# A change to a kernel

A Trainium2 kernel in raw Bass. Each change is traced through the code before it is run; then its result is given, and at the end why.

## The inputs

From the reference program:

~~~python
kernel_name = 'mk_conv_seq_d1_conv_nchw512_r2_6f6ea7'
_drawn_inputs = setup_inputs
def setup_inputs(seed: int=0):
    np.random.seed(seed)
    _w = jnp.asarray
    def _rec_inputs():
        import jax
        import jax.numpy as jnp
        _gk = jax.random.key(seed)
        x = 7.22e-05 + 1 * jax.random.normal(jax.random.fold_in(_gk, 1), (4, 256, 32, 32), jnp.float32)
        return x
    x = _rec_inputs()
    def _L0_conv_setup():
        import jax, jax.numpy as jnp
        import numpy as np
        N_HEADS = 4
        N_GROUPS = 32
        EPS = 1e-05
        def _group_norm(x, w, b):
            bsz, c, h, wd = x.shape
            xg = x.reshape(bsz, N_GROUPS, c // N_GROUPS, h, wd)
            mean = xg.mean(axis=(2, 3, 4), keepdims=True)
            var = xg.var(axis=(2, 3, 4), keepdims=True)
            xg = (xg - mean) * jax.lax.rsqrt(var + EPS)
            x = xg.reshape(bsz, c, h, wd)
            return x * w[None, :, None, None] + b[None, :, None, None]
        def _conv1x1(x, w, b):
            return jnp.einsum('bchw,oc->bohw', x, w) + b[None, :, None, None]
        key = jax.random.key(seed)
        ks = jax.random.split(key, 6)
        c = 256
        x = jax.random.normal(ks[0], (4, c, 32, 32), dtype=jnp.float32)
        s = 1.0 / np.sqrt(c)
        wq = jax.random.normal(ks[1], (c, c), dtype=jnp.float32) * s
        wk = jax.random.normal(ks[2], (c, c), dtype=jnp.float32) * s
        wv = jax.random.normal(ks[3], (c, c), dtype=jnp.float32) * s
        wp = jax.random.normal(ks[4], (c, c), dtype=jnp.float32) * s
        zeros = jnp.zeros((c,), dtype=jnp.float32)
        return {'x': x, 'gn_w': jnp.ones((c,), dtype=jnp.float32), 'gn_b': zeros, 'wq': wq, 'bq': zeros, 'wk': wk, 'bk': zeros, 'wv': wv, 'bv': zeros, 'wp': wp, 'bp': zeros}
    _L0_conv_all = _L0_conv_setup()
    _L0_conv_in = {k: v for k, v in _L0_conv_all.items() if k in ('gn_w', 'gn_b', 'wq', 'bq', 'wk', 'bk', 'wv', 'bv', 'wp', 'bp')}
    del _L0_conv_all
    return {'x': x, 'L0_conv_gn_w': _L0_conv_in['gn_w'], 'L0_conv_gn_b': _L0_conv_in['gn_b'], 'L0_conv_wq': _L0_conv_in['wq'], 'L0_conv_bq': _L0_conv_in['bq'], 'L0_conv_wk': _L0_conv_in['wk'], 'L0_conv_bk': _L0_conv_in['bk'], 'L0_conv_wv': _L0_conv_in['wv'], 'L0_conv_bv': _L0_conv_in['bv'], 'L0_conv_wp': _L0_conv_in['wp'], 'L0_conv_bp': _L0_conv_in['bp']}
def setup_inputs(seed=0):
    import zlib
    import numpy as np
    out = dict(_drawn_inputs(seed))
    spreads = {'L0_conv_gn_w': (1.0, 0.2),
     'L0_conv_gn_b': (0.0, 0.1),
     'L0_conv_bq': (0.0, 0.8),
     'L0_conv_bk': (0.0, 0.8),
     'L0_conv_bv': (0.0, 0.1),
     'L0_conv_bp': (0.0, 0.1)}
    factors = {}
    for name, (base, spread) in spreads.items():
        noise = np.random.default_rng([zlib.crc32(name.encode()), seed]).standard_normal(out[name].shape)
        drawn = base * np.exp(spread * noise) if base else spread * noise
        out[name] = jnp.asarray(drawn.astype(out[name].dtype))
    for name, factor in factors.items():
        out[name] = (out[name] * factor).astype(out[name].dtype)
    return out
~~~

## The kernel

This version passes the check below.

~~~python
from contextlib import ExitStack
import concourse.bass as bass
from concourse import mybir
F32 = mybir.dt.float32
F16 = mybir.dt.float16
ALU = mybir.AluOpType
ACT = mybir.ActivationFunctionType
AX = mybir.AxisListType
def attention_block(nc, x, gn_w, gn_b, wq, bq, wk, bk, wv, bv, wp, bp, out):
    B, C, IH, IW = x.shape
    HW = IH * IW
    P = 128
    HEADS = 4
    D = C // HEADS
    GROUP = C // 32
    CT = C // P
    NK = HW // P
    HALF = HW // 2
    QT = HALF // P
    UNITS = HEADS * 2
    SPU = 4
    CPS = NK // SPU
    SLOTS = UNITS * SPU
    TOTAL = B * SLOTS
    LAG = 4
    TAIL = LAG + 9
    MX_AHEAD = 6
    MXJ = 2 * QT + 1
    PR = 8
    PV = D + 1
    EPS = 1e-5
    Z_SCALE = 512.0
    W_SCALE = 1024.0
    QKV_SCALE = 32.0
    M_SCALE = QKV_SCALE * QKV_SCALE
    O_SCALE = 128.0
    P_LOG = 8.317766166719343
    SM_SCALE = D ** -0.5
    x_v = x.rearrange("b (t p) h w -> b p t (h w)", p=P)
    out_v = out.rearrange("b (t p) h w -> b p t (h w)", p=P)
    JOBS = {0: ("k", 1, 1, 0), 2: ("q", 1, 1, 0), 4: ("v", 1, 0, 0), 5: ("mean", 0, 0, 1), 6: ("o", 1, 1, -1),
            8: ("v", 1, 1, 0), 9: ("var", 0, 0, 1), 10: ("y", 0, 0, -1), 12: ("y", 1, 0, -1), 13: ("o", 0, 0, 0),
            14: ("y", 0, 1, -1), 16: ("k", 0, 0, 1), 17: ("y", 1, 1, -1), 18: ("k", 0, 1, 1), 20: ("q", 0, 0, 1),
            21: ("o", 0, 1, 0), 23: ("q", 0, 1, 1), 24: ("v", 0, 0, 1), 26: ("v", 0, 1, 1), 28: ("k", 1, 0, 1),
            29: ("o", 1, 0, 0), 30: ("q", 1, 0, 1)}
    TAIL_JOBS = {0: ("y", 0, 0, -1), 2: ("y", 1, 0, -1), 4: ("o", 1, 1, -1), 5: ("y", 0, 1, -1), 6: ("y", 1, 1, -1)}
    FIRST_JOBS = [("k", 0, 0), ("k", 0, 1), ("q", 0, 0), ("q", 0, 1), ("k", 1, 0), ("q", 1, 0),
                  ("v", 0, 0), ("v", 0, 1)]
    LONG = ("k", "q", "v", "y")
    ctx = ExitStack()
    with ctx:
        def sb(name, shape, dt=F32):
            return ctx.enter_context(nc.sbuf_tensor(name, shape, dt))
        def sem(name):
            return ctx.enter_context(nc.semaphore(name))
        ident = sb("ident", [P, P])
        group_avg = sb("group_avg", [P, P])
        w_in = {n: sb(f"w_in_{n}", [P, CT, C]) for n in "kqvp"}
        wT = {n: sb(f"wT_{n}", [P, CT, C]) for n in "kqvp"}
        w_sc = {n: sb(f"w_sc_{n}", [P, CT, C]) for n in "kqvp"}
        w_hi = {n: sb(f"w_hi_{n}", [P, CT, C], F16) for n in "kqvp"}
        w_lo = {n: sb(f"w_lo_{n}", [P, CT, C], F16) for n in "kqvp"}
        vec_rows = sb("vec_rows", [6 * CT, P])
        vec_cols = sb("vec_cols", [P, 6 * CT])
        vec = {n: vec_cols[:, CT * m:CT * (m + 1)] for m, n in enumerate(("gn_w", "gn_b", "k", "q", "v", "p"))}
        gam_sc = sb("gam_sc", [P, CT])
        w_gnb = sb("w_gnb", [P, 3, CT])
        bias = {n: sb(f"bias_{n}", [P, CT]) for n in "kqvp"}
        bias_s = {n: sb(f"bias_s_{n}", [P, CT]) for n in "kq"}
        wp_bv = sb("wp_bv", [P, CT])
        xin = sb("xin", [P, CT, HW])
        bn = sb("bn", [P, CT, 2, 6])
        mv = sb("mv", [P, CT, 2])
        gmean = sb("gmean", [P, CT])
        dev = sb("dev", [P, CT])
        dev2 = sb("dev2", [P, CT])
        gvar = sb("gvar", [P, CT])
        veps = sb("veps", [P, CT])
        expo = sb("expo", [P, CT])
        eps = sb("eps", [P, CT])
        first_use = sb("first_use", [P, CT])
        rstd = sb("rstd", [P, CT])
        z_a = sb("z_a", [P, CT])
        z_hi = sb("z_hi", [P, CT, HW], F16)
        z_lo = sb("z_lo", [P, CT, HW], F16)
        e32 = {n: sb(f"e32_{n}", [P, 2, HALF]) for n in "kq"}
        kq_hi = {n: sb(f"st_hi_{n}", [P, HW], F16) for n in "kq"}
        kq_lo = {n: sb(f"st_lo_{n}", [P, HW], F16) for n in "kq"}
        k_both = sb("k_both", [P, HEADS, HW], F16)
        q_twice = sb("q_twice", [P, HEADS, HW], F16)
        k_one = sb("k_one", [D + 1, HEADS, HW], F16)
        q_max = sb("q_max", [D + 1, HEADS, HW], F16)
        v_hi = sb("v_hi", [P, CT, NK, 2, PV], F16)
        v_lo = sb("v_lo", [P, CT, NK, 2, D], F16)
        mx8 = sb("mx8", [P, 2, QT, 2])
        mx4 = sb("mx4", [P, 2, QT])
        shift_row = sb("shift_row", [QT, 2, P], F16)
        p32 = sb("p32", [P, SPU, CPS * HALF])
        p_hi = sb("p_hi", [P, PR, CPS, HALF], F16)
        p_lo = sb("p_lo", [P, PR, CPS, HALF], F16)
        rden = sb("rden", [P, 2, QT])
        o32 = sb("o32", [P, 2, QT, P])
        oT_hi = sb("oT_hi", [P, CT, HW], F16)
        oT_lo = sb("oT_lo", [P, CT, HW], F16)
        y32 = sb("y32", [P, CT, HW])
        xres = sb("xres", [P, CT, HW])
        def pb(name, n=1):
            return ctx.enter_context(nc.psum_tensor(name, [P, 512 * n], F32))
        st = [pb("st0", 2), pb("st1", 2)]
        mxb = [pb("mx0"), pb("mx1")]
        pv = pb("pv")
        gen = pb("gen")
        weight_banks = [st[0][:, 0:512], st[0][:, 512:1024], st[1][:, 0:512], mxb[0]]
        first_banks = [st[0][:, 0:512], st[0][:, 512:1024], st[1][:, 0:512], st[1][:, 512:1024],
                       st[0][:, 0:512], st[0][:, 512:1024], st[1][:, 0:512], st[1][:, 512:1024]]
        pv_v = pv[:, 0:QT * PV].rearrange("p (t n) -> p t n", n=PV)
        s_w = {n: sem(f"s_w_{n}") for n in "kqvp"}
        s_vec = sem("s_vec")
        s_xin = [sem(f"s_xin{t}") for t in range(CT)]
        s_xres = sem("s_xres")
        s_const = sem("s_const")
        s_cfill = sem("s_cfill")
        s_vecT = sem("s_vecT")
        s_cols = sem("s_cols")
        s_wT = sem("s_wT")
        s_gam = sem("s_gam")
        s_wraw = sem("s_wraw")
        s_wsc = sem("s_wsc")
        s_whi = sem("s_whi")
        s_wlo = sem("s_wlo")
        s_gnb = sem("s_gnb")
        s_gnb_v = sem("s_gnb_v")
        s_bias = sem("s_bias")
        s_wpbv = sem("s_wpbv")
        s_mv = sem("s_mv")
        s_gmean = sem("s_gmean")
        s_dev = sem("s_dev")
        s_gvar = sem("s_gvar")
        s_za = sem("s_za")
        s_z32 = sem("s_z32")
        s_zhi = sem("s_zhi")
        s_zlo = [sem(f"s_zlo{t}") for t in range(CT)]
        s_gen_full = sem("s_gen_full")
        s_e32 = {n: sem(f"s_e32_{n}") for n in "kq"}
        s_hi = {n: sem(f"s_hi_{n}") for n in "kqvo"}
        s_lo = {n: sem(f"s_lo_{n}") for n in "kqvo"}
        s_dup = {n: sem(f"s_dup_{n}") for n in "kq"}
        s_first = {n: [sem(f"s_first_{n}{h}") for h in range(2)] for n in "kq"}
        s_first_low = {n: sem(f"s_first_low_{n}") for n in "kq"}
        s_mx_full = sem("s_mx_full")
        s_mx_free = sem("s_mx_free")
        s_shift = sem("s_shift")
        s_shift_dma = sem("s_shift_dma")
        s_st = sem("s_st")
        s_exp = sem("s_exp")
        s_phi = sem("s_phi")
        s_plo_dve = sem("s_plo_dve")
        s_plo_pool = sem("s_plo_pool")
        s_pv = sem("s_pv")
        s_o32 = sem("s_o32")
        s_y = sem("s_y")
        s_yx = sem("s_yx")
        s_out = sem("s_out")
        s_ones = sem("s_ones")
        block = ctx.enter_context(nc.Block())
        def wait(eng, s, v):
            if v > 0:
                eng.wait_ge(s, v)
        def place(G):
            return divmod(G, SLOTS)
        def job_at(G):
            b, g = place(G)
            table = JOBS if b < B else TAIL_JOBS
            if G < 0 or g not in table:
                return None
            kind, i, j, rel = table[g]
            return (kind, i, j, b + rel) if 0 <= b + rel < B else None
        def tail_bank(G):
            return st[0][:, 0:512] if G == TOTAL + max(TAIL_JOBS) else gen
        def nth(i, j, b):
            return 4 * b + 2 * i + j
        def slot_of(G):
            return G if 0 <= G < TOTAL else None
        def maxima_at(G):
            U, n = divmod(G + MX_AHEAD, SPU)
            return (U, 2 * n) if U < B * UNITS else None
        def shift_at(G):
            return (G + 2) // SPU if G % SPU == 2 and (G + 2) // SPU < B * UNITS else None
        def long_at(G):
            todo = job_at(G)
            return todo is not None and todo[0] in LONG
        def unit(U):
            b, u = divmod(U, UNITS)
            return b, 2 * (u // 4) + u % 2, (u // 2) % 2
        def lo_on_dve(G):
            return G % SPU == 1
        def dve_lows(G):
            return sum(lo_on_dve(n) for n in range(G + 1))
        def wait_p_lo(eng, G):
            if lo_on_dve(G):
                wait(eng, s_plo_dve, dve_lows(G))
            else:
                wait(eng, s_plo_pool, G + 1 - dve_lows(G))
        def halves(j):
            return slice(j * HALF, (j + 1) * HALF)
        def v_rows(tile, i, j):
            return tile[:, i, 4 * j:4 * j + 4, :, 0:D].rearrange("p c h d -> p (c h) d")
        def p_of(tile, G):
            return tile[:, G % SPU, :].rearrange("p (c n) -> p c n", n=HALF)
        @block.sync
        def _(sp):
            for t in range(CT):
                sp.dma_start(xin[:, t, :], x_v[0, :, t, :]).then_inc(s_xin[t], 16)
            for n, w in (("v", wv), ("p", wp)):
                sp.dma_start(w_in[n][:, :, :], w.rearrange("(t p) c -> p t c", p=P)).then_inc(s_w[n], 16)
            def load_next(b, t):
                wait(sp, s_zlo[t], b)
                sp.dma_start(xin[:, t, :], x_v[b, :, t, :]).then_inc(s_xin[t], 16)
            def dup(n, p, b, h, signal):
                wait(sp, (s_lo if n == "k" else s_hi)[n], nth(p, 1, b) + 1)
                top, second = (k_both, kq_lo[n]) if n == "k" else (q_twice, kq_hi[n])
                rows = slice(h * D, (h + 1) * D)
                sp.dma_start(top[0:D, 2 * p + h, :], kq_hi[n][rows, :]).then_inc(signal, 16)
                sp.dma_start(top[D:P, 2 * p + h, :], second[rows, :]).then_inc(signal, 16)
            def dup_low(n, p, b, signal):
                wait(sp, s_lo[n], nth(p, 1, b) + 1)
                dst, src = (k_one, kq_hi[n]) if n == "k" else (q_max, kq_lo[n])
                for h in range(2):
                    sp.dma_start(dst[0:D, 2 * p + h, :], src[h * D:(h + 1) * D, :]).then_inc(signal, 16)
            def dup_all(n, p, b):
                for h in range(2):
                    dup(n, p, b, h, s_dup[n])
                dup_low(n, p, b, s_dup[n])
            def shift_to_row(U):
                _, head, half = unit(U)
                wait(sp, s_mx_free, MXJ * (U + 1))
                sp.dma_start(q_max[D:D + 1, head, halves(half)], shift_row[:, U % 2, :]).then_inc(s_shift_dma, 16)
            def store(b, j):
                for i in range(CT):
                    wait(sp, s_yx, 4 * b + 2 * j + i + 1)
                    sp.dma_start(out_v[b, :, i, halves(j)], y32[:, i, halves(j)]).then_inc(s_out, 16)
            def slot(G):
                b, g = place(G)
                U = shift_at(G)
                if U is not None:
                    shift_to_row(U)
                if g == 2 and b < B:
                    dup_all("k", 1, b)
                if g == 4 and b < B:
                    dup_all("q", 1, b)
                if b > 0 and g == (14 if b < B else 3):
                    store(b - 1, 0)
                if b > 0 and g == (19 if b < B else 7):
                    store(b - 1, 1)
                if g in (16, 17) and b + 2 < B:
                    load_next(b + 2, g - 16)
                if g == 23 and b < B:
                    wait(sp, s_yx, 4 * b)
                    sp.dma_start(xres[:, :, :], x_v[b]).then_inc(s_xres, 16)
                if g == 20 and b + 1 < B:
                    dup_all("k", 0, b + 1)
                if g == 25 and b + 1 < B:
                    dup_all("q", 0, b + 1)
            for n in "kq":
                for h in range(2):
                    dup(n, 0, 0, h, s_first[n][h])
            for n in "kq":
                dup_low(n, 0, 0, s_first_low[n])
            for t in range(CT):
                load_next(1, t)
            for n in "kq":
                for signal in (*s_first[n], s_first_low[n]):
                    sp.wait_ge(signal, 16 * 2)
                sp.sem_inc(s_dup[n], 16 * 6)
            shift_to_row(0)
            for G in range(TOTAL + TAIL):
                slot(G)
            sp.wait_ge(s_out, 16 * 4 * B)
        @block.tensor
        def _(pe):
            held = []
            def bank_empty():
                if not held:
                    return
                kind, i, j, b = held.pop()
                if kind in "kq":
                    wait(pe, s_e32[kind], nth(i, j, b) + 1)
                elif kind in "vo":
                    wait(pe, s_lo[kind], nth(i, j, b) + 1)
                elif kind == "y":
                    wait(pe, s_y, 4 * b + i + 2 * j + 1)
                else:
                    wait(pe, {"mean": s_gmean, "var": s_gvar, "gnb": s_gnb, "gnb_v": s_gnb_v, "wpbv": s_wpbv}[kind], b + 1)
            def parts(dst, lhs, rhs, first=True):
                for t in range(CT):
                    (lh, ll), (rh, rl) = lhs(t), rhs(t)
                    for n, (a, c) in enumerate(((lh, rh), (lh, rl), (ll, rh))):
                        yield nc.tensor.matmul(dst, a, c, start=first and t == 0 and n == 0,
                                               stop=t == CT - 1 and n == 2, skip_group_check=True)
            def job(kind, i, j, b, bank=gen):
                if kind in "kqv":
                    for t in range(CT):
                        wait(pe, s_zlo[t], b + 1)
                if kind == "mean":
                    wait(pe, s_mv, b + 1)
                if kind == "var":
                    wait(pe, s_dev, b + 1)
                if kind == "o":
                    wait(pe, s_o32, UNITS * b + 4 * i + 2 * j + 2)
                if kind == "y":
                    wait(pe, s_lo["o"], nth(1, j, b) + 1)
                if bank is gen:
                    bank_empty()
                half = halves(j)
                o = slice(i * P, (i + 1) * P)
                if kind in "kq":
                    for mm in parts(bank[:, :], lambda t: (w_hi[kind][:, t, o], w_lo[kind][:, t, o]),
                                    lambda t: (z_hi[:, t, half], z_lo[:, t, half])):
                        last = mm
                if kind == "v":
                    for c in range(4):
                        k = slice((4 * j + c) * P, (4 * j + c + 1) * P)
                        for mm in parts(bank[:, c * P:(c + 1) * P], lambda t: (z_hi[:, t, k], z_lo[:, t, k]),
                                        lambda t: (w_hi["v"][:, t, o], w_lo["v"][:, t, o]), first=c == 0):
                            last = mm
                if kind == "y":
                    for mm in parts(bank[:, :], lambda t: (w_hi["p"][:, t, o], w_lo["p"][:, t, o]),
                                    lambda t: (oT_hi[:, t, half], oT_lo[:, t, half])):
                        last = mm
                if kind == "o":
                    for q in range(QT):
                        last = nc.tensor.transpose(bank[:, q * P:(q + 1) * P], o32[:, j, q, :], ident[:, :])
                if kind == "mean":
                    last = nc.tensor.matmul(bank[:, 0:CT], group_avg[:, :], mv[:, :, 0], start=True, stop=True)
                if kind == "var":
                    last = nc.tensor.matmul(bank[:, 0:CT], group_avg[:, :], dev2[:, :], start=True, stop=True)
                last.then_inc(s_gen_full, 1)
                if bank is gen:
                    held.append((kind, i, j, b))
            def maximum(U, j):
                _, head, half = unit(U)
                wait(pe, s_mx_free, MXJ * U + j - 1)
                q = half * HALF + (j // 2) * P
                nc.tensor.matmul(mxb[(MXJ * U + j) % 2][:, :], q_twice[:, head, q:q + P],
                                 k_both[:, head, (j % 2) * 512:(j % 2 + 1) * 512],
                                 start=True, stop=True).then_inc(s_mx_full, 1)
            def shift_transpose(U):
                n = MXJ * U + MXJ - 1
                wait(pe, s_mx_free, n - 1)
                wait(pe, s_shift, U + 1)
                nc.tensor.transpose(mxb[n % 2][0:QT, 0:P], mx4[:, U % 2, :], ident[:, :]).then_inc(s_mx_full, 1)
            def scores(G):
                U, s = divmod(G, SPU)
                _, head, half = unit(U)
                q = halves(half)
                if s == 0:
                    wait(pe, s_shift_dma, 16 * (U + 1))
                wait(pe, s_exp, G - 1)
                for c in range(CPS):
                    k = slice((CPS * s + c) * P, (CPS * s + c + 1) * P)
                    dst = st[G % 2][:, c * HALF:(c + 1) * HALF]
                    nc.tensor.matmul(dst, k_both[:, head, k], q_twice[:, head, q], start=True, stop=False)
                    last = nc.tensor.matmul(dst, k_one[:, head, k], q_max[:, head, q], start=False, stop=True)
                last.then_inc(s_st, 1)
            def weigh(G):
                U, s = divmod(G, SPU)
                b, head, _ = unit(U)
                wait(pe, s_phi, G + 1)
                wait_p_lo(pe, G)
                if s == 0:
                    wait(pe, s_o32, U)
                    if U % 4 == 0:
                        wait(pe, s_lo["v"], U // 2 + 2)
                for c in range(CPS):
                    k = CPS * s + c
                    vh, vl = v_hi[:, head // 2, k, head % 2, :], v_lo[:, head // 2, k, head % 2, :]
                    for q in range(QT):
                        qs = slice(q * P, (q + 1) * P)
                        hi, lo = p_hi[:, G % PR, c, qs], p_lo[:, G % PR, c, qs]
                        nc.tensor.matmul(pv_v[:, q, :], hi, vh, start=k == 0 and q == 0,
                                         stop=False, skip_group_check=True)
                        nc.tensor.matmul(pv_v[:, q, 0:D], hi, vl, start=False, stop=False, skip_group_check=True)
                        last = nc.tensor.matmul(pv_v[:, q, :], lo, vh, start=False,
                                                stop=k == NK - 1, skip_group_check=True)
                last.then_inc(s_pv, 1)
            def slot(G):
                if G < TOTAL:
                    scores(G)
                done, top, todo, old = shift_at(G), maxima_at(G), job_at(G), slot_of(G - LAG)
                early = done is not None and long_at(G)
                if early:
                    job(*todo)
                if done is not None:
                    shift_transpose(done)
                if top:
                    U, n = top
                    if n == 0 and U % 4 == 0:
                        for kind in "kq":
                            wait(pe, s_dup[kind], 16 * 6 * (U // 4 + 1))
                    maximum(U, n)
                if todo and not early:
                    job(*todo, tail_bank(G))
                if early and old is not None:
                    weigh(old)
                if top:
                    maximum(U, n + 1)
                if old is not None and not early:
                    weigh(old)
            def transpose_weights(m, n):
                pe.wait_ge(s_w[n], 16)
                for t in range(CT):
                    for o in range(CT):
                        last = nc.tensor.transpose(weight_banks[m][:, t * C + o * P:t * C + (o + 1) * P],
                                                   w_in[n][:, o, t * P:(t + 1) * P], ident[:, :])
                last.then_inc(s_wT, 1)
            def times_column(matrices, signal):
                bank_empty()
                for m, (n, column) in enumerate(matrices):
                    for o in range(CT):
                        for t in range(CT):
                            last = nc.tensor.matmul(gen[:, m * CT + o:m * CT + o + 1],
                                                    wT[n][:, t, o * P:(o + 1) * P], column[:, t:t + 1],
                                                    start=m == o == t == 0, stop=t == CT - 1, skip_group_check=True)
                last.then_inc(s_gen_full, 1)
                held.append((signal, 0, 0, 0))
            pe.wait_ge(s_const, 2)
            pe.wait_ge(s_vec, 16 * 6)
            nc.tensor.transpose(pv[:, 0:6 * CT], vec_rows[:, :], ident[0:6 * CT, 0:6 * CT]).then_inc(s_vecT, 1)
            job("mean", 0, 0, 0)
            transpose_weights(0, "k")
            job("var", 0, 0, 0)
            transpose_weights(1, "q")
            transpose_weights(2, "v")
            pe.wait_ge(s_wraw, 2)
            pe.wait_ge(s_cols, 1)
            times_column([("k", vec["gn_b"]), ("q", vec["gn_b"])], "gnb")
            transpose_weights(3, "p")
            for n, ((kind, i, j), bank) in enumerate(zip(FIRST_JOBS, first_banks)):
                pe.wait_ge(s_wlo, {"k": 1, "q": 2, "v": 3}[kind])
                if n < 3:
                    pe.wait_ge(s_wraw, max(n + 1, 2))
                    pe.wait_ge(s_wsc, (n + 1) * CT)
                if n >= 4:
                    pe.wait_ge(s_e32["k" if n < 6 else "q"], n % 2 + 1)
                job(kind, i, j, 0, bank)
            times_column([("v", vec["gn_b"])], "gnb_v")
            for n in "kq":
                pe.wait_ge(s_first[n][0], 16 * 2)
            pe.wait_ge(s_wraw, 4)
            pe.wait_ge(s_wsc, 4 * CT)
            for j in range(MXJ - 1):
                maximum(0, j)
            pe.wait_ge(s_bias, 3)
            times_column([("p", bias["v"])], "wpbv")
            shift_transpose(0)
            for n in "kq":
                pe.wait_ge(s_first[n][1], 16 * 2)
            for j in range(4):
                maximum(1, j)
            pe.wait_ge(s_e32["k"], 3)
            pe.wait_ge(s_e32["q"], 3)
            pe.wait_ge(s_lo["v"], 2)
            for n in "kq":
                pe.wait_ge(s_first_low[n], 16 * 2)
            pe.wait_ge(s_ones, 2)
            for G in range(TOTAL + TAIL):
                slot(G)
        @block.scalar
        def _(act):
            filled = [0]
            for m, a in enumerate((gn_w, gn_b, bk, bq, bv, bp)):
                act.dma_start(vec_rows[CT * m:CT * (m + 1), :], a.rearrange("(t p) -> t p", p=P)).then_inc(s_vec, 16)
            for n, w in (("k", wk), ("q", wq)):
                act.dma_start(w_in[n][:, :, :], w.rearrange("(t p) c -> p t c", p=P)).then_inc(s_w[n], 16)
            act.wait_ge(s_const, 2)
            nc.scalar.activation(first_use[:, :], eps[:, :], ACT.Exp)
            def bank_full():
                filled[0] += 1
                act.wait_ge(s_gen_full, filled[0])
            def job(kind, i, j, b, bank=gen):
                bank_full()
                if kind in "kq":
                    wait(act, s_lo[kind], nth(i, j, b) - 1)
                    nc.scalar.activation(e32[kind][:, j, :], bank[:, :], ACT.Identity, bias=bias_s[kind][:, i:i + 1],
                                         scale=QKV_SCALE / (Z_SCALE * W_SCALE)).then_inc(s_e32[kind], 1)
                if kind == "v":
                    nc.scalar.activation(v_rows(v_hi, i, j), bank[:, :].rearrange("p (n d) -> p n d", d=D), ACT.Copy,
                                         scale=QKV_SCALE / (Z_SCALE * W_SCALE)).then_inc(s_hi["v"], 1)
                if kind == "o":
                    nc.scalar.activation(oT_hi[:, i, halves(j)], bank[:, :], ACT.Copy, scale=O_SCALE)\
                      .then_inc(s_hi["o"], 1)
                if kind == "y":
                    act.wait_ge(s_bias, 4)
                    wait(act, s_out, 64 * b)
                    nc.scalar.activation(y32[:, i, halves(j)], bank[:, :], ACT.Identity,
                                         bias=bias["p"][:, i:i + 1], scale=1.0 / (O_SCALE * W_SCALE)).then_inc(s_y, 1)
                if kind == "mean":
                    nc.scalar.activation(gmean[:, :], bank[:, 0:CT], ACT.Copy).then_inc(s_gmean, 1)
                if kind == "var":
                    nc.scalar.activation(gvar[:, :], bank[:, 0:CT], ACT.Copy).then_inc(s_gvar, 1)
            def exponent(G):
                wait(act, s_st, G + 1)
                if G >= SPU:
                    wait_p_lo(act, G - SPU)
                nc.scalar.activation(p32[:, G % SPU, :], st[G % 2][:, :], ACT.Exp, scale=SM_SCALE / M_SCALE)\
                  .then_inc(s_exp, 1)
            def p_high(G):
                wait(act, s_exp, G + 1)
                wait(act, s_pv, G + 1 - PR)
                nc.scalar.activation(p_hi[:, G % PR, :, :], p_of(p32, G), ACT.Copy).then_inc(s_phi, 1)
            def slot(G):
                b, g = place(G)
                if G < TOTAL:
                    exponent(G)
                if slot_of(G - 1) is not None:
                    p_high(G - 1)
                todo = job_at(G)
                if todo:
                    job(*todo, tail_bank(G))
                if g in (12, 13) and b + 1 < B:
                    z_high(b + 1, g - 12)
            def z_high(b, t):
                wait(act, s_z32, CT * b + t + 1)
                nc.scalar.activation(z_hi[:, t, :], xin[:, t, :], ACT.Copy).then_inc(s_zhi, 1)
            def from_bank(dst, signal):
                bank_full()
                nc.scalar.activation(dst, gen[:, 0:dst.free_size()], ACT.Copy).then_inc(signal, 1)
            def raw_weights(m, n):
                act.wait_ge(s_wT, m + 1)
                nc.scalar.activation(wT[n][:, :, :], weight_banks[m][:, :].rearrange("p (t o) -> p t o", t=CT),
                                     ACT.Copy).then_inc(s_wraw, 1)
            def split_weights(m, n):
                for t in range(CT):
                    scale = W_SCALE if n == "p" else gam_sc[:, t:t + 1]
                    nc.scalar.activation(w_sc[n][:, t, :], weight_banks[m][:, t * C:(t + 1) * C], ACT.Copy,
                                         scale=scale).then_inc(s_wsc, 1)
                act.wait_ge(s_wsc, CT * (m + 1))
                nc.scalar.activation(w_hi[n][:, :, :], w_sc[n][:, :, :], ACT.Copy).then_inc(s_whi, 1)
            job("mean", 0, 0, 0)
            raw_weights(0, "k")
            job("var", 0, 0, 0)
            raw_weights(1, "q")
            act.wait_ge(s_gam, 1)
            split_weights(0, "k")
            z_high(0, 0)
            z_high(0, 1)
            from_bank(w_gnb[:, 0:2, :].rearrange("p n o -> p (n o)"), s_gnb)
            split_weights(1, "q")
            raw_weights(2, "v")
            split_weights(2, "v")
            raw_weights(3, "p")
            act.wait_ge(s_bias, 2)
            for (kind, i, j), bank in zip(FIRST_JOBS, first_banks):
                job(kind, i, j, 0, bank)
            from_bank(w_gnb[:, 2, :], s_gnb_v)
            split_weights(3, "p")
            from_bank(wp_bv[:, :], s_wpbv)
            for G in range(TOTAL + TAIL):
                slot(G)
        @block.vector
        def _(dve):
            def then(ins):
                dve.drain()
            def row_max(U, j):
                wait(dve, s_mx_full, MXJ * U + j + 1)
                nc.vector.reduce_max(mx8[:, U % 2, j // 2, j % 2:j % 2 + 1], mxb[(MXJ * U + j) % 2][:, :], AX.X)\
                  .then_inc(s_mx_free, 1)
            def join_max(U):
                wait(dve, s_mx_free, MXJ * U + 2 * QT)
                nc.vector.tensor_tensor(mx4[:, U % 2, :], mx8[:, U % 2, :, 0], mx8[:, U % 2, :, 1], ALU.max)\
                  .then_inc(s_shift, 1)
            def row_out(U):
                n = MXJ * U + MXJ - 1
                wait(dve, s_mx_full, n + 1)
                wait(dve, s_shift_dma, 16 * (U - 1))
                nc.vector.tensor_scalar(shift_row[:, U % 2, :], mxb[n % 2][0:QT, 0:P], -1.0 / M_SCALE,
                                        P_LOG / SM_SCALE, ALU.mult, ALU.add).then_inc(s_mx_free, 1)
            def low(kind, i, j, b):
                wait(dve, s_hi[kind], nth(i, j, b) + 1)
                if kind in "kq":
                    half = halves(j)
                    nc.vector.tensor_tensor(kq_lo[kind][:, half], e32[kind][:, j, :], kq_hi[kind][:, half],
                                            ALU.subtract).then_inc(s_lo[kind], 1)
                    return
                if kind == "v":
                    hi, lo, scale = v_rows(v_hi, i, j), v_rows(v_lo, i, j), QKV_SCALE / (Z_SCALE * W_SCALE)
                    full = low_bank[0][:, :].rearrange("p (n d) -> p n d", d=D)
                else:
                    hi, lo, scale = oT_hi[:, i, halves(j)], oT_lo[:, i, halves(j)], O_SCALE
                    full = low_bank[0][:, :]
                nc.vector.scalar_tensor_tensor(out=lo, in0=full, scalar=scale, in1=hi, op0=ALU.mult,
                                               op1=ALU.subtract).then_inc(s_lo[kind], 1)
            low_bank = [gen]
            def p_low(G):
                wait(dve, s_phi, G + 1)
                nc.vector.tensor_tensor(p_lo[:, G % PR, :, :], p_of(p32, G), p_hi[:, G % PR, :, :], ALU.subtract)\
                  .then_inc(s_plo_dve, 1)
            def normalise(U):
                _, head, half = unit(U)
                wait(dve, s_pv, SPU * (U + 1))
                then(nc.vector.reciprocal(rden[:, U % 2, :], pv_v[:, :, D]))
                nc.vector.tensor_tensor(o32[:, half, :, (U % 2) * D:(U % 2 + 1) * D], pv_v[:, :, 0:D],
                                        rden[:, U % 2, :].unsqueeze(2).to_broadcast([P, QT, D]), ALU.mult)\
                  .then_inc(s_o32, 1)
            def channel_stats(b, t):
                wait(dve, s_xin[t], 16 * (b + 1))
                for n in range(2):
                    then(nc.vector.bn_stats(bn[:, t, n, :], xin[:, t, n * 512:(n + 1) * 512]))
                ins = nc.vector.bn_aggr(mv[:, t, :], bn[:, t, :, :].rearrange("p n s -> p (n s)"))
                if t == CT - 1:
                    ins.then_inc(s_mv, 1)
            def about_group_mean(b):
                wait(dve, s_gmean, b + 1)
                wait(dve, s_mv, b + 1)
                then(nc.vector.tensor_tensor(dev[:, :], mv[:, :, 0], gmean[:, :], ALU.subtract))
                then(nc.vector.tensor_tensor(dev[:, :], dev[:, :], dev[:, :], ALU.mult))
                nc.vector.tensor_tensor(dev2[:, :], dev[:, :], mv[:, :, 1], ALU.add).then_inc(s_dev, 1)
            def z_of(b, t):
                wait(dve, s_za, b + 1)
                nc.vector.tensor_scalar(xin[:, t, :], xin[:, t, :], gmean[:, t:t + 1], z_a[:, t:t + 1],
                                        ALU.subtract, ALU.mult).then_inc(s_z32, 1)
            def z_low(b):
                wait(dve, s_zhi, CT * (b + 1))
                nc.vector.tensor_tensor(z_lo[:, CT - 1, :], xin[:, CT - 1, :], z_hi[:, CT - 1, :], ALU.subtract)\
                  .then_inc(s_zlo[CT - 1], 1)
            def residual(i, j, b):
                wait(dve, s_y, 4 * b + i + 2 * j + 1)
                wait(dve, s_xres, 16 * (b + 1))
                nc.vector.tensor_tensor(y32[:, i, halves(j)], y32[:, i, halves(j)], xres[:, i, halves(j)], ALU.add)\
                  .then_inc(s_yx, 1)
            def slot(G):
                b, g = place(G)
                s = G % SPU
                old = slot_of(G - LAG - 1)
                if old is not None and old % SPU == SPU - 1:
                    normalise(old // SPU)
                done, top = shift_at(G), maxima_at(G)
                early = done is not None and long_at(G)
                U, n = top or (None, None)
                todo = job_at(G - 1)
                if early and todo and todo[0] in "kqvo":
                    low(*todo)
                if done is not None:
                    row_out(done)
                if top:
                    row_max(U, n)
                if not early and todo and todo[0] in "kqvo":
                    low(*todo)
                if todo and todo[0] == "y" and G > TOTAL:
                    residual(*todo[1:])
                if top:
                    row_max(U, n + 1)
                if slot_of(G - 2) is not None and lo_on_dve(G - 2):
                    p_low(G - 2)
                if top and n == 2 * QT - 2:
                    join_max(U)
                if b + 1 < B:
                    if g in (0, 2):
                        channel_stats(b + 1, g // 2)
                    if g == 6:
                        about_group_mean(b + 1)
                    if g in (11, 12):
                        z_of(b + 1, g - 11)
                    if g == 14:
                        z_low(b + 1)
            nc.vector.memset(v_hi[:, :, :, :, D], QKV_SCALE).then_inc(s_ones, 1)
            for t in range(CT):
                channel_stats(0, t)
            dve.wait_ge(s_vecT, 1)
            nc.vector.tensor_copy(vec_cols[:, :], pv[:, 0:6 * CT]).then_inc(s_cols, 1)
            dve.wait_ge(s_cols, 1)
            nc.vector.tensor_scalar(gam_sc[:, :], vec["gn_w"], W_SCALE, None, ALU.mult).then_inc(s_gam, 1)
            about_group_mean(0)
            for t in range(CT):
                z_of(0, t)
            z_low(0)
            dve.wait_ge(s_gnb, 1)
            for m, n in enumerate("kq"):
                then(nc.vector.tensor_tensor(bias[n][:, :], w_gnb[:, m, :], vec[n], ALU.add))
                nc.vector.tensor_scalar(bias_s[n][:, :], bias[n][:, :], QKV_SCALE, None, ALU.mult)\
                  .then_inc(s_bias, 1)
            for kind, i, j in FIRST_JOBS[:4]:
                low(kind, i, j, 0)
            dve.wait_ge(s_gnb_v, 1)
            nc.vector.tensor_tensor(bias["v"][:, :], w_gnb[:, 2, :], vec["v"], ALU.add).then_inc(s_bias, 1)
            for j in range(MXJ - 1):
                row_max(0, j)
            join_max(0)
            row_out(0)
            for j in range(4):
                row_max(1, j)
            for (kind, i, j), bank in zip(FIRST_JOBS[4:], first_banks[4:]):
                low_bank[0] = bank
                low(kind, i, j, 0)
            low_bank[0] = gen
            dve.wait_ge(s_wpbv, 1)
            nc.vector.tensor_tensor(bias["p"][:, :], wp_bv[:, :], vec["p"], ALU.add).then_inc(s_bias, 1)
            for G in range(TOTAL + TAIL):
                slot(G)
        @block.gpsimd
        def _(pool):
            def then(ins):
                pool.drain()
            def norm_factors(b):
                wait(pool, s_gvar, b + 1)
                then(nc.gpsimd.tensor_tensor(veps[:, :], gvar[:, :], eps[:, :], ALU.add))
                then(nc.gpsimd.tensor_tensor(rstd[:, :], veps[:, :], expo[:, :], ALU.pow))
                then(nc.gpsimd.tensor_tensor(z_a[:, :], rstd[:, :], rstd[:, :], ALU.mult))
                then(nc.gpsimd.tensor_tensor(z_a[:, :], z_a[:, :], veps[:, :], ALU.mult))
                then(nc.gpsimd.tensor_scalar(z_a[:, :], z_a[:, :], -0.5 * Z_SCALE, 1.5 * Z_SCALE, ALU.mult, ALU.add))
                nc.gpsimd.tensor_tensor(z_a[:, :], z_a[:, :], rstd[:, :], ALU.mult).then_inc(s_za, 1)
            def z_low(b):
                wait(pool, s_zhi, CT * b + 1)
                nc.gpsimd.tensor_tensor(z_lo[:, 0, :], xin[:, 0, :], z_hi[:, 0, :], ALU.subtract).then_inc(s_zlo[0], 1)
            def high(kind, i, j, b):
                wait(pool, s_e32[kind], nth(i, j, b) + 1)
                wait(pool, s_dup[kind], 16 * 6 * (2 * b + i))
                nc.gpsimd.tensor_copy(kq_hi[kind][:, halves(j)], e32[kind][:, j, :]).then_inc(s_hi[kind], 1)
            def residual(i, j, b):
                wait(pool, s_y, 4 * b + i + 2 * j + 1)
                wait(pool, s_xres, 16 * (b + 1))
                nc.gpsimd.tensor_tensor(y32[:, i, halves(j)], y32[:, i, halves(j)], xres[:, i, halves(j)], ALU.add)\
                  .then_inc(s_yx, 1)
            def p_low(G):
                wait(pool, s_phi, G + 1)
                nc.gpsimd.tensor_tensor(p_lo[:, G % PR, :, :], p_of(p32, G), p_hi[:, G % PR, :, :], ALU.subtract)\
                  .then_inc(s_plo_pool, 1)
            def slot(G):
                b, g = place(G)
                todo = job_at(G - 1)
                if todo and todo[0] in "kq":
                    high(*todo)
                if slot_of(G - 2) is not None and not lo_on_dve(G - 2):
                    p_low(G - 2)
                if todo and todo[0] == "y" and G <= TOTAL:
                    residual(*todo[1:])
                if b + 1 < B:
                    if g == 10:
                        norm_factors(b + 1)
                    if g == 13:
                        z_low(b + 1)
            nc.gpsimd.memset(ident[:, :], 0.0).then_inc(s_cfill, 1)
            nc.gpsimd.memset(group_avg[:, :], 1.0 / GROUP).then_inc(s_cfill, 1)
            nc.gpsimd.memset(expo[:, :], -0.5).then_inc(s_cfill, 1)
            nc.gpsimd.memset(eps[:, :], EPS).then_inc(s_cfill, 1)
            pool.wait_ge(s_cfill, 4)
            nc.gpsimd.affine_select(out=ident[:, :], in_=ident[:, :], compare_op=ALU.not_equal, fill=1.0, base=0,
                                    pattern=[[-1, P]], channel_multiplier=1).then_inc(s_const, 1)
            blocks = group_avg[:, :].rearrange("p (g n) -> p g n", n=GROUP)
            then(nc.gpsimd.affine_select(out=blocks, in_=blocks, compare_op=ALU.is_ge, fill=0.0, base=0,
                                         pattern=[[-GROUP, P // GROUP], [0, GROUP]], channel_multiplier=1))
            nc.gpsimd.affine_select(out=blocks, in_=blocks, compare_op=ALU.is_ge, fill=0.0, base=GROUP - 1,
                                    pattern=[[GROUP, P // GROUP], [0, GROUP]], channel_multiplier=-1)\
              .then_inc(s_const, 1)
            pool.drain()
            nc.gpsimd.memset(k_one[D:D + 1, :, :], M_SCALE).then_inc(s_ones, 1)
            pool.drain()
            def low_weights(m, n):
                pool.wait_ge(s_whi, m + 1)
                nc.gpsimd.tensor_tensor(w_lo[n][:, :, :], w_sc[n][:, :, :], w_hi[n][:, :, :], ALU.subtract)\
                  .then_inc(s_wlo, 1)
            norm_factors(0)
            low_weights(0, "k")
            z_low(0)
            low_weights(1, "q")
            low_weights(2, "v")
            for kind, i, j in FIRST_JOBS[:6]:
                high(kind, i, j, 0)
            low_weights(3, "p")
            for G in range(TOTAL + TAIL):
                slot(G)
_INS = ["x", "L0_conv_gn_w", "L0_conv_gn_b", "L0_conv_wq", "L0_conv_bq", "L0_conv_wk", "L0_conv_bk",
        "L0_conv_wv", "L0_conv_bv", "L0_conv_wp", "L0_conv_bp"]
def kernel(**inputs):
    import numpy as _np
    import concourse.bacc as _bacc
    from concourse import mybir as _mybir
    from concourse.bass_utils import run_bass_kernel_spmd as _run
    nc = _bacc.Bacc("TRN2", target_bir_lowering=False, num_devices=1)
    arrays, args = {}, []
    for name in _INS:
        a = _np.ascontiguousarray(inputs[name])
        arrays[f"in_{name}_dram"] = a
        args.append(nc.dram_tensor(f"in_{name}_dram", a.shape, _mybir.dt.from_np(a.dtype), kind="ExternalInput").ap())
    shape = inputs["x"].shape
    args.append(nc.dram_tensor("out_0_dram", shape, _mybir.dt.float32, kind="ExternalOutput").ap())
    attention_block(nc, *args)
    r = _run(nc, [arrays], core_ids=[0])
    return r.results[0]["out_0_dram"]
~~~

## The check

Each version is built for the chip and then run in the instruction-level simulator with its race detector on. The run must end, and the outputs must be finite and agree with the reference within bounds. A version can fail by a data race, a semaphore race, a deadlock, NaN or inf, wrong values, a read of memory that it has not written, or a refusal by the build. The simulator fills memory that was never written with NaN and refuses most reads of bytes that still belong to an earlier tile.

## Change 1, to the kernel above

~~~diff
--- before.py
+++ after.py
@@ -38,11 +38,11 @@
     SM_SCALE = D ** -0.5
     x_v = x.rearrange("b (t p) h w -> b p t (h w)", p=P)
     out_v = out.rearrange("b (t p) h w -> b p t (h w)", p=P)
-    JOBS = {0: ("k", 1, 1, 0), 2: ("q", 1, 1, 0), 4: ("v", 1, 0, 0), 5: ("mean", 0, 0, 1), 6: ("o", 1, 1, -1),
-            8: ("v", 1, 1, 0), 9: ("var", 0, 0, 1), 10: ("y", 0, 0, -1), 12: ("y", 1, 0, -1), 13: ("o", 0, 0, 0),
-            14: ("y", 0, 1, -1), 16: ("k", 0, 0, 1), 17: ("y", 1, 1, -1), 18: ("k", 0, 1, 1), 20: ("q", 0, 0, 1),
-            21: ("o", 0, 1, 0), 23: ("q", 0, 1, 1), 24: ("v", 0, 0, 1), 26: ("v", 0, 1, 1), 28: ("k", 1, 0, 1),
-            29: ("o", 1, 0, 0), 30: ("q", 1, 0, 1)}
+    JOBS = {0: ("k", 1, 1, 0), 1: ("y", 0, 0, -1), 2: ("q", 1, 1, 0), 3: ("y", 1, 0, -1), 5: ("o", 1, 1, -1),
+            7: ("y", 0, 1, -1), 8: ("mean", 0, 0, 1), 9: ("y", 1, 1, -1), 10: ("var", 0, 0, 1), 11: ("v", 1, 0, 0),
+            13: ("o", 0, 0, 0), 15: ("v", 1, 1, 0), 17: ("k", 0, 0, 1), 18: ("k", 0, 1, 1), 19: ("q", 0, 0, 1),
+            20: ("q", 0, 1, 1), 21: ("o", 0, 1, 0), 23: ("v", 0, 0, 1), 25: ("v", 0, 1, 1), 27: ("k", 1, 0, 1),
+            28: ("q", 1, 0, 1), 29: ("o", 1, 0, 0)}
     TAIL_JOBS = {0: ("y", 0, 0, -1), 2: ("y", 1, 0, -1), 4: ("o", 1, 1, -1), 5: ("y", 0, 1, -1), 6: ("y", 1, 1, -1)}
     FIRST_JOBS = [("k", 0, 0), ("k", 0, 1), ("q", 0, 0), ("q", 0, 1), ("k", 1, 0), ("q", 1, 0),
                   ("v", 0, 0), ("v", 0, 1)]
@@ -193,7 +193,7 @@
             b, u = divmod(U, UNITS)
             return b, 2 * (u // 4) + u % 2, (u // 2) % 2
         def lo_on_dve(G):
-            return G % SPU == 1
+            return G % SPU == 0
         def dve_lows(G):
             return sum(lo_on_dve(n) for n in range(G + 1))
         def wait_p_lo(eng, G):
@@ -248,18 +248,18 @@
                     dup_all("k", 1, b)
                 if g == 4 and b < B:
                     dup_all("q", 1, b)
-                if b > 0 and g == (14 if b < B else 3):
+                if b > 0 and g == (5 if b < B else 3):
                     store(b - 1, 0)
-                if b > 0 and g == (19 if b < B else 7):
+                if b > 0 and g == (11 if b < B else 7):
                     store(b - 1, 1)
-                if g in (16, 17) and b + 2 < B:
-                    load_next(b + 2, g - 16)
-                if g == 23 and b < B:
+                if g in (17, 18) and b + 2 < B:
+                    load_next(b + 2, g - 17)
+                if g == 27 and b < B:
                     wait(sp, s_yx, 4 * b)
                     sp.dma_start(xres[:, :, :], x_v[b]).then_inc(s_xres, 16)
-                if g == 20 and b + 1 < B:
+                if g == 21 and b + 1 < B:
                     dup_all("k", 0, b + 1)
-                if g == 25 and b + 1 < B:
+                if g == 22 and b + 1 < B:
                     dup_all("q", 0, b + 1)
             for n in "kq":
                 for h in range(2):
@@ -517,8 +517,8 @@
                 todo = job_at(G)
                 if todo:
                     job(*todo, tail_bank(G))
-                if g in (12, 13) and b + 1 < B:
-                    z_high(b + 1, g - 12)
+                if g in (13, 14) and b + 1 < B:
+                    z_high(b + 1, g - 13)
             def z_high(b, t):
                 wait(act, s_z32, CT * b + t + 1)
                 nc.scalar.activation(z_hi[:, t, :], xin[:, t, :], ACT.Copy).then_inc(s_zhi, 1)
@@ -657,11 +657,11 @@
                 if b + 1 < B:
                     if g in (0, 2):
                         channel_stats(b + 1, g // 2)
-                    if g == 6:
+                    if g == 9:
                         about_group_mean(b + 1)
-                    if g in (11, 12):
-                        z_of(b + 1, g - 11)
-                    if g == 14:
+                    if g in (12, 13):
+                        z_of(b + 1, g - 12)
+                    if g == 15:
                         z_low(b + 1)
             nc.vector.memset(v_hi[:, :, :, :, D], QKV_SCALE).then_inc(s_ones, 1)
             for t in range(CT):
@@ -735,9 +735,9 @@
                 if todo and todo[0] == "y" and G <= TOTAL:
                     residual(*todo[1:])
                 if b + 1 < B:
-                    if g == 10:
+                    if g == 11:
                         norm_factors(b + 1)
-                    if g == 13:
+                    if g == 14:
                         z_low(b + 1)
             nc.gpsimd.memset(ident[:, :], 0.0).then_inc(s_cfill, 1)
             nc.gpsimd.memset(group_avg[:, :], 1.0 / GROUP).then_inc(s_cfill, 1)
~~~

### Trace

1. The hunks in order.
 - JOBS: the slot of every projection, transpose, mean, var and output job; touches `gen`, `z_hi`/`z_lo`, `oT_*`, `e32`, `v_*`, `y32`, `s_gen_full`.
 - `lo_on_dve`: `p_low` goes to the Vector engine for G % 4 == 0; touches `p_lo`, `s_plo_dve`, `s_plo_pool`.
 - Sync: stores at g = 5, 11; `load_next` at 17, 18; `xres` at 27; dups at 21, 22.
 - Scalar: `z_high` at 13, 14.
 - Vector: `about_group_mean` at 9, `z_of` at 12, 13, `z_low` at 15.
 - Pool: `norm_factors` at 11, `z_low` at 14.

2. JOBS order against the counts. `nth(i, j, b)` is 4b + 2i + j, so each kind must run (0,0), (0,1), (1,0), (1,1).
 - k: 17, 18, 27, then 0 of the next block. q: 19, 20, 28, then 2. v: 23, 25, then 11, 15. o: 13, 21, 29, then 5. All agree.
 - y counts 4b + i + 2j: slots 1 (0,0), 3 (1,0), 7 (0,1), 9 (1,1). This agrees.
 - PE, ACT and DVE all read the same table, so `filled[0]` still follows `s_gen_full`.

3. Does the `gen` handover stall with adjacent jobs at 17, 18, 19, 20? At 18, `bank_empty` waits `s_e32["k"]` for the job of slot 17, which ACT posts in its own slot 17. ACT's job at 18 has nth 5 and waits `s_lo["k"]` >= 4; the fourth low is k(1,1,0), done by DVE at slot 1. Slot 18 is a shift slot and `long_at(18)` is true, so PE issues the job before `shift_transpose`, and DVE takes `low` before `row_out`. Slot 2 behaves likewise. This closes without a cycle.

4. `lo_on_dve`. For G = 0, `dve_lows(0)` = 1, and DVE emits `p_low(0)` at slot 2. For G = 1, 2, 3 the pool count G + 1 - 1 is 1, 2, 3, matching the pool's order. `exponent(4)` waits for `p_low(0)`, issued at DVE slot 2. `weigh(0)` comes at PE slot 4. Both waits use the same predicate, so the counts agree for a middle trip (G = 64: 17 on DVE) and at the last slots too.

5. Output path. At slot 1 of block b, y(0,0,b-1) waits `s_lo["o"]` >= 4(b-1)+3; o(1,0,b-1) ran at slot 29 and its low at 30. y(0,1,b-1) at 7 needs o(1,1,b-1), issued at 5, whose `s_o32` target 8b is met by `normalise(8b-1)` at DVE slot 4. `oT` half 0 is rewritten at 13, after y at 1 and 3; half 1 at 21, after 7 and 9. The store at g = 5 needs `s_yx` from residuals at pool slots 2 and 4; the one at 11 needs slots 8 and 10. `xres` at 27 waits `s_yx` >= 4b, all earlier residuals. This path closes.

6. Normalisation chain for b+1. Mean is at 8, gmean on ACT at 8, `about_group_mean` at 9, var at 10, `norm_factors` at 11, `z_of` at 12 and 13, `z_high` at 13 and 14, pool `z_low` at 14, DVE `z_low` at 15, k at 17 waiting `s_zlo` >= b + 2. Each producer precedes its consumer. `load_next` at 17, 18 waits `s_zlo[t]` of the same batch, so `xin` is not refilled early.

7. Who still reads the old `z_hi` and `z_lo` when `z_high(b+1, t)` writes? The buffers have a single copy: `z_hi = sb("z_hi", [P, CT, HW], F16)`. Readers of batch b after its block starts are k(1,1,b) at 0, q(1,1,b) at 2, v(1,0,b) at 11 and v(1,1,b) at 15. In the passing kernel the last such reader was at slot 8, with `z_high` at 12: ACT had passed `bank_full()` for that job, so its `s_gen_full` wait ordered PE's reads before the rewrite. Now v(1,1,b) is issued at 15, while the rewrite stands at ACT slots 13 and 14.

8. Is the write held back some other way? With b = 0, ACT slot 13 runs `exponent(13)`, `p_high(12)`, the o(0,0,0) job, then `z_high(1, 0)`, whose only wait is `wait(act, s_z32, CT * b + t + 1)` = 3. That is DVE's `z_of(1,0)`, at slot 12. Nothing there waits for v(1,1,0). ACT meets that job's `s_gen_full` only in slot 15, after both writes. The write is therefore not ordered after the read.

9. Is the read perhaps ordered after the write, giving plain wrong values without a race? PE at slot 15 first runs `scores(15)`, waiting `s_exp` >= 14, posted by `exponent(13)`, before `z_high(1,0)` in ACT's stream. `maximum(5, 2)` waits `s_mx_free` >= 46, posted by DVE's `row_max(5, 0)` in slot 14; DVE waits on `s_zhi` only at slot 15. `bank_empty` waits for o(0,0,0)'s low, which needs only ACT's o job, also ahead of `z_high`. The job's own `wait(pe, s_zlo[t], b + 1)` is `>= 1`, already met by batch 0. `weigh(10)` at slot 14 needs `s_phi` >= 11, earlier still. The first PE wait beyond the write is `scores(16)` with `s_exp` >= 15, after the v job. So neither direction is ordered.

10. The size of the overlap: v(1,1,0) reads `z_hi[:, t, k]` and `z_lo[:, t, k]` for tokens 512..1023 and both t. ACT writes `z_hi[:, 0, :]` and `z_hi[:, 1, :]` whole. Pool's `z_low(1)` at 14, waiting `s_zhi` >= 3, and DVE's at 15 write `z_lo` with no wait on this job either. The bytes are the same ones. The Trainium skill's overview says the engines run in parallel and only semaphores order them, so unsynchronised access is a hazard. The fault stands. It would also mix batch 1's z into batch 0's v, a secondary wrong-value fault.

11. Remaining places. v(1,0,b) at 11 runs before `z_high` at 13, and ACT's `bank_full` for it in slot 11 orders it. `weigh` for U = 4 at slot 20 waits `s_lo["v"]` >= 4, met by DVE's low at slot 16. v(0,·,b+1) at 23 and 25 rewrites columns last read by `weigh(15)` at slot 19; ACT's write follows PE's later job through `bank_full`. Dups at 21 and 22 follow the lows of 18 and 20, at DVE 19 and 21. No deadlock appears.

12. Weighing. The first fault met is in block 0: ACT's `z_high(1, t)` against PE's v(1,1,0) reads of `z_hi`, with the `z_lo` pair close behind. It needs no particular timing to be unordered. Wrong v values would follow only if the run went on. The forecast is a data race.

Verdict before the run: it fails with a data race (chance of passing: 3 in 100).

### Result

The version failed with a data race.

~~~text
RaceCondition: Single-core race (core 0)
READ(z_hi) without proper synchronization with prior op WRITE(z_hi) which is Activation instruction #74, but this READ is only synchronized with Activation instructions through #73.
Prior Instruction I-6170 : ACT Activation wait:S[s_z32]>=3 out=[dt.float16@z_hi_set:[[2048, 128], [1, 1024]]] in=[dt.float32@xin_set:[[2048, 128], [1, 1024]], 0, 1, 0] func=ActivationFunctionType.Copy  update:S[s_zhi]++1
Current Instruction I-1038 :  PE Matmult wait:S[s_lo_o]>=1 out=[dt.float32@gen_set:[[512, 128], [1, 128]]] in=[dt.float16@w_hi_v_set+128:[[512, 128], [1, 128]], dt.float16@z_hi_set+512:[[2048, 128], [1, 128]]] start_tensor_calc=True stop_tensor_calc=False tile_size=(128, 128) tile_position=(0, 0) 
~~~

## Trying a fix

Steps 7 to 9 found this: I-6170 is `z_high(1, 0)` with `s_z32` >= 3, and I-1038 is v(1,1,0) reading `z_hi` from token 512 after `bank_empty` on `s_lo_o` >= 1. Exchanging entries 13 and 15 restores the order for both buffers through `bank_full`.

~~~diff
--- before.py
+++ after.py
@@ -41,5 +41,5 @@
     JOBS = {0: ("k", 1, 1, 0), 1: ("y", 0, 0, -1), 2: ("q", 1, 1, 0), 3: ("y", 1, 0, -1), 5: ("o", 1, 1, -1),
             7: ("y", 0, 1, -1), 8: ("mean", 0, 0, 1), 9: ("y", 1, 1, -1), 10: ("var", 0, 0, 1), 11: ("v", 1, 0, 0),
-            13: ("o", 0, 0, 0), 15: ("v", 1, 1, 0), 17: ("k", 0, 0, 1), 18: ("k", 0, 1, 1), 19: ("q", 0, 0, 1),
+            13: ("v", 1, 1, 0), 15: ("o", 0, 0, 0), 17: ("k", 0, 0, 1), 18: ("k", 0, 1, 1), 19: ("q", 0, 0, 1),
             20: ("q", 0, 1, 1), 21: ("o", 0, 1, 0), 23: ("v", 0, 0, 1), 25: ("v", 0, 1, 1), 27: ("k", 1, 0, 1),
             28: ("q", 1, 0, 1), 29: ("o", 1, 0, 0)}
~~~

At slot 13 the scalar stream runs `job` before `z_high`, so its `s_gen_full` wait covers v(1,1,b), and both `z_low` writes follow `s_zhi`. Each kind keeps its `nth` order. The transpose at 15 needs `s_o32` >= 8b + 2, posted at slot 12, and its low at 16 precedes the job at 17. `o32` half 0 is next rewritten at 24. The main risk is a second fault hidden elsewhere in the new table. Chance of passing: 90 in 100.

The patched version passed the check.

The run confirms that the exchange closes the race and that the new table builds and ends with right values; it was not run on a chip. The patch cures the fault and adds no wait. It gives up the change's slot 15 for v(1, 1, b) and slot 13 for o(0, 0, b). Another way, which was not run, is to move the chain: `z_high` to 15 and 16, with the pool's `z_low` at 15 or 16 and the Vector engine's at 16.

## Why change 1 failed

A rewrite of a single-copy buffer by an engine other than the reader must be ordered after the last read of the old contents, by a wait or a chain of waits. Here the order comes from one stream: ACT passes `bank_full()` for a job, and whatever it issues later follows that job's reads. In the first kernel v(1, 1) at slot 8 and `z_high` from 12 gave this protection with no wait written for it.

A chip could give wrong values: the Trainium skill's overview calls unsynchronised access by parallel engines a real hazard, and no semaphore keeps batch 1's z out of batch 0's v.

The trace in hindsight. The forecast was right. Steps 7 to 9 decided it, and the message's #73 and #74 confirm step 9.

Two side remarks are false. Step 3, "Slot 2 behaves likewise", holds for PE only: at slot 2 DVE looks at `job_at(1)`, a y or, in block 0, none, so there is no `low` before `row_out`. Step 10's "with no wait on this job either" holds for the pool's `z_low(1)` only: DVE's stands at slot 15 behind `row_max(5, 3)`, whose `s_mx_full` target 9·5 + 4 = 49 is posted by PE's `maximum(5, 3)`, issued after v(1, 1, 0), so that write does come after the job's reads.

Step 10's second pair, the pool's write of `z_lo`, was not reported by any run. The patched version lacks it, because both `z_low` calls wait on `s_zhi`, posted after ACT's `bank_full()` for v(1, 1). The mixed values of step 10 go too.

To carry over. When a job table is reordered over a single-copy buffer, compare the slot of the last reader with the slot of the next batch's rewrite, and check that some wait orders the rewrite after that reader's completion, either in the writing engine's own stream or through another engine, as `s_zhi` does for the `z_low` calls.
